# A change to a kernel

A Trainium2 kernel in raw Bass. Each change is traced through the code before it is run; then its result is given, and at the end why.

## The inputs

From the reference program:

~~~python
kernel_name = 'mk_vit_tower_d1_tok_img768_r4_ff21cc'
~~~

The reference program's inputs, by name, type and shape:

~~~text
x: float32 [32, 3, 96, 96]
L0_tok_ln_weight: float32 [3840]
L0_tok_ln_bias: float32 [3840]
L0_tok_proj_weight: float32 [192, 3840]
L0_tok_proj_bias: float32 [192]
L0_attn_time_decay: float32 [192]
L0_attn_time_first: float32 [192]
L0_attn_mix_k: float32 [192]
L0_attn_mix_v: float32 [192]
L0_attn_mix_r: float32 [192]
L0_attn_Wk: float32 [192, 192]
L0_attn_Wv: float32 [192, 192]
L0_attn_Wr: float32 [192, 192]
L0_attn_Wo: float32 [192, 192]
L0_ffn_gate_weight: float32 [16, 192]
L0_ffn_Wg: float32 [16, 768, 192]
L0_ffn_Wu: float32 [16, 768, 192]
L0_ffn_Wd: float32 [16, 192, 768]
L0_ffn_Ws_g: float32 [384, 192]
L0_ffn_Ws_u: float32 [384, 192]
L0_ffn_Ws_d: float32 [192, 384]
~~~

## The kernel

This version passes the check below. Parts that the changes do not touch are left out, as marked.

~~~python
import concourse.bass as bass
from concourse import mybir
from contextlib import ExitStack
B, CH, HW, PATCH = 32, 3, 96, 16
SEG = (HW // PATCH) ** 2
T = B * SEG
C = 192
CB = C - 128
PD = PATCH * PATCH * 5 * CH
WIN = CH * ((PATCH + 2) ** 2 - 4)
KC = 120
NJ = WIN // KC
NT = T // 128
NS = T // SEG + T // SEG // 2
SA = B
HT = T // 2
E, TOPK = 16, 2
CAP = -(-T // E * TOPK)
HC = CAP // 2
F = 4 * C
FM = F // 128
FS = F * 2 // 4
FSM = FS // 128
XR = C + E
FD = FM * C
WE = 2 * F + FD + F
WSH = 2 * FS + FSM * C + FS
GR = 2 * F + F
SLOTS = 4
SPLITS = 3
YO = 4
XSC = 256.0
WSC = 2048.0
ROUNDS = 15
UPPER = 7
NFULL = WIN // 128
SHORT = 3
ROWS = [128] * NFULL
ROWS.insert(SHORT, WIN - 128 * NFULL)
LN_EPS = 1e-5
NEG = -1e38
def vit_tower_kernel(nc, xwin, wshift, kconst, proj_b, chan, wattn, gate_t, wshared, wexp_gu, wexp_d, wexp_last, out):
# ... lines 43 to 47 left out
    ALU = mybir.AluOpType
    ACT = mybir.ActivationFunctionType
    AX = mybir.AxisListType
    ds = bass.ds
    ctx = ExitStack()
    with ctx:
        def sb(name, shape, dt=fp32):
            return ctx.enter_context(nc.sbuf_tensor(name, shape, dt))
        def sem(name):
            return ctx.enter_context(nc.semaphore(name))
        xrows = nc.dram_tensor("xrows", (T, XR), fp32).ap()
        SL = NS * (SEG + 1)
# ... lines 60 to 65 left out
        KCN = sb("KCN", [128, NJ, 11])
# ... lines 67 to 77 left out
        XW = sb("XW", [128, NT * C])
# ... lines 79 to 89 left out
        WA = sb("WA", [128, 8, C])
        WG = sb("WG", [128, 2, E])
        GZ = sb("GZ", [128, 2, 2, 2 * E])
        WS = sb("WS", [128, WSH])
        ring = sb("ring", [128, 4, WE])
        def slot(R, k):
            return R[:, k * SL:(k + 1) * SL].rearrange("p (s t) -> p s t", s=NS)
        def flat(R, k, n=NS * SEG):
            return R[:, k * SL:k * SL + n]
        xt, dx = flat(R2, 0), flat(R2, 1)
        WM = R2[:, 2 * SL:2 * SL + 8 * C].rearrange("p (m k x c) -> p m k x c", m=2, k=2, x=2)
# ... lines 101 to 107 left out
        yv = yy.rearrange("p (s t) -> p s t", s=NS)
        xt2 = R2[:, 0:2 * T].rearrange("p (k t) -> p k t", k=2)
        o_fs = 2 * T
        sgs = R2[:, o_fs:o_fs + 2 * 384].rearrange("p (b t) -> p b t", b=2)
# ... lines 112 to 120 left out
        def carve(n, dt=None):
            a = R1[:, o[0]:o[0] + n]
            o[0] += n
            return a if dt is None else a.bitcast(dt)
# ... lines 125 to 164 left out
        before = sb("before", [128, 128], bf16)
        tri = sb("tri", [128, 128])
        srow = sb("srow", [HC, 2, 128])
        ids = sb("ids", [HC, 16, 128], f16)
        bdig = sb("bdig", [HC, 18, E], f16)
# ... lines 170 to 173 left out
        ps = ctx.enter_context(nc.psum_tensor("ps", [128, 8, 512], fp32))
# ... lines 175 to 195 left out
        s_b1 = sem("s_b1")
        s_xt2 = sem("s_xt2")
        s_xu = sem("s_xu")
        s_hs = sem("s_hs")
        s_same = sem("s_same")
# ... lines 201 to 243 left out
        s_sc = sem("s_sc")
        s_st = sem("s_st")
        s_srow = sem("s_srow")
        s_rowd = sem("s_rowd")
        s_cnt = sem("s_cnt")
# ... lines 249 to 273 left out
        def units_of(b):
            return units[2 * b + 2:2 * b + 4]
        def digit(b):
            return float(4 ** ((UPPER if b < UPPER else ROUNDS) - 1 - b))
        def cand(b):
            return trial[:, b, :] if b in (0, UPPER) else cands[:, b % 2, :]
        def gate_round(c):
            return (3 * c + 2) // 2
        gap = {(3 * c + 2) // 2 + 1: c for c in range(3 * FSM)}
        parts = {"G": (0, 2 * F), "R": (2 * F, GR), "D": (GR, WE)}
        def tokcol(i):
            return i // 2, 256 * (i % 2)
# ... lines 286 to 290 left out
        def views(s0, s1):
            return (lambda x: x[:, s0:s1, :].rearrange("p s t -> p (s t)"), lambda x: x[:, s0:s1, 1:],
                    lambda x: x[:, s0:s1, 0:SEG])
        def sqcol(i):
            return (6, i) if i < ln_parts[0][1] else (4, 448 + i)
        def block_rows(d, j):
            n = 128 * NFULL
            return d[0:n].rearrange("(p j) w -> p j w", j=NFULL)[:, j - (j > SHORT), :] if j != SHORT else d[n:WIN]
        @block.sync
        def _(sp):
# ... lines 301 to 311 left out
            def weights(e, x):
                c0, c1 = parts[x]
                sp.dma_start(ring[:, e % SLOTS, c0:c1], wexp[x][e]).then_inc(s_we[x][e % SLOTS], 16)
            sp.wait_ge(s_y, 3)
            for e in range(2):
# ... lines 317 to 319 left out
            sp.dma_start(xrows.rearrange("(i p) c -> p i c", p=128)[:, :, 0:C], xn[:]).then_inc(s_rowd, 16)
            sp.wait_ge(s_srow, 1)
            byseg = xrows.rearrange("(s h p) c -> p h s c", s=8, h=2)
            for hh in range(2):
                sp.dma_start(byseg[:, hh, :, C:XR], srow[:, hh].rearrange("p (s e) -> p s e", e=E)).then_inc(s_rowd, 16)
            for e in range(2, SLOTS):
                for x in parts:
# ... lines 327 to 390 left out
            def gather(e):
                for hh in range(2):
                    g.indirect_dma_start(xg[e][:, hh, :], None, xrows,
                                         bass.IndirectOffsetOnAxis(idx[:, 2 * e + hh:2 * e + hh + 1], 0)).then_inc(s_xg[e], 16)
            def scatter(e):
                if e:
                    pool.wait_ge(s_add[0], e * 16)
                    pool.wait_ge(s_add[1], e * 16)
                for hh in range(2):
                    pool.wait_ge(s_yo, 2 * e + hh + 1)
                    g.indirect_dma_start(out, bass.IndirectOffsetOnAxis(idx[:, 2 * e + hh:2 * e + hh + 1], 0),
                                         yo[:, e % YO, hh, :], None, compute_op=ALU.add).then_inc(s_add[hh], 16)
# ... lines 403 to 410 left out
            for e in range(E):
                scatter(e)
                if e + 6 < E:
                    gather(e + 6)
            pool.wait_ge(s_add[0], 16 * E)
            pool.wait_ge(s_add[1], 16 * E)
        @block.scalar
        def _(act):
            a = nc.scalar
            a.preload_act_table_set("natural_log_exp_and_others")
            n = 128 * NFULL
            act.dma_start(chn[:], chan).then_inc(s_ch, 16)
            kf = kconst.rearrange("p j w -> (p j) w")
            act.dma_start(KCN[0:WIN - n, SHORT, :], kf[n:WIN]).then_inc(s_kl, 16)
            act.dma_start(KCN[:, SHORT + 1:NJ, :],
                          kf[0:n].rearrange("(p j) w -> p j w", j=NFULL)[:, SHORT:]).then_inc(s_kl, 16)
            act.dma_start(pbr[:], proj_b).then_inc(s_pb, 16)
            act.wait_ge(s_kc, 16)
            def first_shift(j):
                n = ROWS[j]
                act.wait_ge(s_ws[j], 16)
                if j == SHORT:
                    act.wait_ge(s_kl, 32)
                a.activation(Wc[0:n, j, 0:C], Ws[0:n, j, 0, :], ACT.Copy, scale=KCN[0:n, j, 0:1]).then_inc(s_wf, 1)
            first_shift(0)
            for j in range(NJ):
                if j + 1 < NJ:
                    first_shift(j + 1)
                if j == 1:
                    act.wait_ge(s_ch, 16)
                    a.activation(wdec[:], chn[:, :, 3], ACT.Exp).then_inc(s_w, 1)
                n = ROWS[j]
                act.wait_ge(s_xw[j], 16)
                if j >= 2:
                    act.wait_ge(s_sq, j - 1)
                a.activation(Xq[0:n, j % 2, :], Xs[0:n, j, :], ACT.Square).then_inc(s_xq, 1)
            act.wait_ge(s_wa, 16)
            act.wait_ge(s_om, 1)
            for w, m in enumerate((0, 2)):
                for k in range(2):
                    a.activation(WM[:, w, k, 0, :], WA[:, 4 * k + m, :], ACT.Copy, scale=chn[:, k, m:m + 1])
                    last = a.activation(WM[:, w, k, 1, :], WA[:, 4 * k + m, :], ACT.Copy, scale=onem[:, k, m:m + 1])
            last.then_inc(s_wm, 1)
            act.wait_ge(s_lb, 1)
            a.copy(bsum[:, 0, :], ps[:, 7, 0:C])
            a.copy(bsum[:, 1, :], ps[:, 5, 0:C]).then_inc(s_bs, 1)
            act.wait_ge(s_tok, 1)
            a.copy(csum[:, 0, :], ps[:, 5, 256:256 + C]).then_inc(s_cs, 1)
            a.copy(csum[:, 1, :], ps[:, 7, 256:256 + C]).then_inc(s_cs, 1)
            for n in range(2):
                act.wait_ge(s_tp[0], 4 * n + 4)
                a.copy(xt[:, 512 * n:512 * n + 512], ps[:, n, :])
            act.wait_ge(s_tp[0], NT)
            a.copy(xt[:, 1024:T], ps[:, 2, 0:128]).then_inc(s_xt[0], 1)
            act.wait_ge(s_pad, 2)
            def region(n):
                return ps[:, n % 8, 0:288].rearrange("p (s t) -> p s t", t=SEG)
            def keys_or_values(x, n0, n1):
                for n in range(n0, n1):
                    q = n % 6
                    act.wait_ge(s_proj, n + 1)
                    a.copy(x[:, 8 * q:8 * q + 8, 1:SEG + 1], region(n)).then_inc(s_ev, 1)
            def exponentials(k_):
                q, s0, s1 = groups[k_]
                for k, x in enumerate((aa, bb)):
                    act.wait_ge(s_arg, 2 * k_ + k + 1)
                    a.activation(x[:, s0:s1, 1:], x[:, s0:s1, 1:], ACT.Exp).then_inc(s_exp, 1)
            def logarithms(k_):
                q, s0, s1 = groups[k_]
                act.wait_ge(s_den, k_ + 1)
                a.activation(ld[:, s0:s1, 1:], den[:, s0:s1, 0:SEG], ACT.Ln).then_inc(s_ln, 1)
            def sigmoids(n, k_):
                q, s0, s1 = groups[k_]
                z = zz[:, s0:s1, 1:]
                act.wait_ge(s_zz, n + 1)
                a.activation(gg[:, s0:s1, 1:], z, ACT.Sigmoid, scale=-1.0).then_inc(s_sig, 1)
                a.activation(g1[:, s0:s1, 1:], z, ACT.Sigmoid).then_inc(s_sig, 1)
                a.activation(so[:, s0:s1, 1:], z, ACT.Sigmoid, scale=-1.0, bias=uw[:, q:q + 1]).then_inc(s_sig, 1)
            def receptance(n):
                for p in range(12 + 2 * n, 14 + 2 * n):
                    q = rorder[p - 12] % 6
                    act.wait_ge(s_proj, p + 1)
                    a.activation(er[:, 8 * q:8 * q + 8, 1:SEG + 1], region(rorder[p - 12]), ACT.Sigmoid).then_inc(s_ev, 1)
            keys_or_values(kp, 0, 2)
            exponentials(0)
            keys_or_values(kp, 2, 4)
            exponentials(1)
            keys_or_values(kp, 4, 6)
            keys_or_values(vv, 6, 8)
            logarithms(0)
            exponentials(2)
            for k in (1, 2):
                logarithms(k)
            for n, k_ in enumerate(second):
                sigmoids(n, k_)
                if n == 0:
                    keys_or_values(vv, 8, 12)
                receptance(n)
            def tokens_high(j):
                i0, i1 = ln_parts[j]
                act.wait_ge(s_xn[1], i1)
                a.activation(xhl[:, i0:i1, 0, :], xr[:, i0:i1, :], ACT.Copy, scale=XSC).then_inc(s_xh, 1)
            for n in range(2):
                tokens_high(n)
                act.wait_ge(s_tp[1], 4 * n + 4)
                a.copy(xt2[:, 0, 512 * n:512 * n + 512], ps[:, n, :]).then_inc(s_xt[1], 1)
            act.wait_ge(s_tp[1], NT)
            a.copy(xt2[:, 0, 1024:T], ps[:, 2, 0:128]).then_inc(s_xt[1], 1)
            act.wait_ge(s_sl, 1)
            a.activation(sc, ps[:, 6, 0:CAP], ACT.Sigmoid).then_inc(s_sc, 1)
            act.wait_ge(s_st, 1)
            a.copy(srow[:].rearrange("p h q -> p (h q)"), ps[0:HC, 6, 256:512]).then_inc(s_srow, 1)
            act.wait_ge(s_xt2, 3)
            for n in range(3):
                c0, c1 = 512 * n, min(T, 512 * n + 512)
                last = a.copy(xt2[64:128, 1, c0:c1], ps[0:64, 3 + n, 0:c1 - c0])
            last.then_inc(s_xu, 1)
            def high_part(e, x):
                c0, c1 = parts[x]
                act.wait_ge(s_we[x][e % SLOTS], 16 * (e // SLOTS + 1))
                a.activation(wsplit[:, e % SPLITS, 0, c0:c1], ring[:, e % SLOTS, c0:c1], ACT.Copy,
                             scale=WSC).then_inc(s_hi, 1)
            def high(e):
                for x in "GR":
                    high_part(e, x)
            def count_third(b):
                act.wait_ge(s_cand, b + 1)
                with nc.allow_low_precision(reason="whole numbers up to 144"):
                    a.activation(eq, af, ACT.Sign, bias=cand(b)[:, 4:5], accum_out=cnt[:, 2:3]).then_inc(s_ca, 1)
            third = {b: [c for c in gap.values() if gate_round(c) == b] for b in range(ROUNDS)}
            def shared_gate(c):
                act.wait_ge(s_gu, c + 1)
                if c >= 2:
                    act.wait_ge(s_hs, c - 1)
                a.activation(sgs[:, c % 2, :], ps[:, 2 * (c % 3), 0:384], ACT.Silu).then_inc(s_ssg, 1)
            for b in range(ROUNDS):
                count_third(b)
                for c in third[b]:
                    shared_gate(c)
            ahead = {1: (0, "G"), 2: (0, "R"), 3: (1, "G"), 4: (1, "R")}
            for i in range(NT):
                act.wait_ge(s_dn, i + 1)
                a.copy(h[:, i, :], ps[:, i % 2, 0:C]).then_inc(s_ysh, 1)
                if i in ahead:
                    high_part(*ahead[i])
            def xg_out(e):
                act.wait_ge(s_xgt, e + 1)
                a.copy(xgT[:, e % 2].rearrange("p x k t -> p k x t"),
                       ps[:, 4:6, 0:2 * CAP].rearrange("p k (x t) -> p k x t", x=2)).then_inc(s_xgs, 1)
            def y_out(e):
                act.wait_ge(s_ed, e + 1)
                a.copy(yT[:, e % 2, :], ps[:, 7, 0:2 * CAP]).then_inc(s_yts, 1)
            def gates(e, q):
                act.wait_ge(s_eu, 2 * e + q + 1)
                a.activation(sg[:, 3 * q:3 * q + 3, :], ps[:, q, 0:3 * CAP].rearrange("p (m t) -> p m t", m=3),
                             ACT.Silu, scale=1.0 / (XSC * WSC)).then_inc(s_sg, 1)
            xg_out(0)
            for e in range(E):
                gates(e, 0)
                if e + 2 < E:
                    high(e + 2)
                if e:
                    y_out(e - 1)
                if e + 1 < E:
                    xg_out(e + 1)
                gates(e, 1)
            y_out(E - 1)
        @block.vector
        def _(dve):
            v = nc.vector
            v.memset(first[:], 0.0).then_inc(s_first, 1)
            dve.wait_ge(s_first, 1)
            for gq in range(4):
                last = v.memset(first[32 * gq:32 * gq + 1, :], 1.0)
            last.then_inc(s_first, 1)
            dve.wait_ge(s_kc, 16)
            v.tensor_copy(Wc[:, 0:SHORT, C], KCN[:, 0:SHORT, 10])
            def shifts(j):
                n = ROWS[j]
                dve.wait_ge(s_wf, j + 1)
                if j == SHORT:
                    dve.wait_ge(s_kl, 32)
                    v.tensor_copy(Wc[0:n, j, C:C + 1], KCN[0:n, j, 10:11])
                    v.tensor_copy(Wc[:, j + 1:NJ, C], KCN[:, j + 1:NJ, 10])
                for s in range(1, 5):
                    if s > 1:
                        dve.wait_ge(s_acc, 3 * j + s - 1)
                    v.scalar_tensor_tensor(Wc[0:n, j, 0:C], Ws[0:n, j, s, :], KCN[0:n, j, s:s + 1], Wc[0:n, j, 0:C],
                                           ALU.mult, ALU.add).then_inc(s_acc if s < 4 else s_wc, 1)
            def squares_sum(j):
                n = ROWS[j]
                dve.wait_ge(s_xq, j + 1)
                if j == 0:
                    v.tensor_scalar(sqs, Xq[:, 0, :], KCN[:, 0, 10:11], None, ALU.mult).then_inc(s_sq, 1)
                else:
                    dve.wait_ge(s_sq, j)
                    v.scalar_tensor_tensor(sqs[0:n], Xq[0:n, j % 2, :], KCN[0:n, j, 10:11], sqs[0:n], ALU.mult,
                                           ALU.add).then_inc(s_sq, 1)
            shifts(0)
            for j in range(NJ):
                if j + 1 < NJ:
                    shifts(j + 1)
                squares_sum(j)
            v.memset(small[:], 0.0).then_inc(s_sgn, 1)
            v.memset(cnt[:, 3:4], 126.0)
            dve.wait_ge(s_sgn, 1)
            v.memset(small[:, 8:12], 1.0)
            v.memset(small[:, 12:13], -1.0).then_inc(s_sgn, 1)
            dve.wait_ge(s_ch, 16)
            v.tensor_scalar(onem[:], chn[:, :, 0:3], -1.0, 1.0, ALU.mult, ALU.add).then_inc(s_om, 1)
            v.tensor_scalar(mix1[:], chn[:, :, 0:3], -1.0, None, ALU.add).then_inc(s_om, 1)
            dve.wait_ge(s_w, 1)
            v.tensor_tensor(uw[:], chn[:, :, 4], wdec[:], ALU.subtract).then_inc(s_om, 1)
            dve.wait_ge(s_pad, 1)
            for q, (s0, s1) in enumerate(((0, SA), (SA, NS))):
                v.tensor_scalar(wp[:, s0:s1, 1:], wp[:, s0:s1, 1:], wdec[:, q:q + 1], None, ALU.subtract).then_inc(s_wp, 1)
            dve.wait_ge(s_const, 1)
            v.tensor_reduce(emask[:], ident[:].rearrange("p (a e) -> p e a", e=E), AX.X, ALU.add).then_inc(s_same, 1)
            v.tensor_reduce(rmask[:], ident[:].rearrange("p (h a e) -> p e h a", h=2, a=4), AX.X, ALU.add)
            v.tensor_reduce(amask[:], ident[:].rearrange("p (h a e) -> p a h e", h=2, a=4), AX.XY, ALU.add).then_inc(s_mask, 1)
            v.tensor_tensor(fold[:], ident[:, 0:64], ident[:, 64:128], ALU.add).then_inc(s_mask, 1)
            dve.wait_ge(s_same, 1)
            v.tensor_copy(same[:].rearrange("p (s e) -> p s e", e=E), emask[:].unsqueeze(1).to_broadcast([128, 8, E])).then_inc(s_same, 1)
            dve.wait_ge(s_same, 2)
            dve.wait_ge(s_const, 2)
            v.tensor_tensor(before[:], same[:], tri[:], ALU.mult).then_inc(s_mask, 1)
            def means(k):
                dve.wait_ge(s_tok, 2 + k)
                if k == 0:
                    v.tensor_scalar(nmu[:, 0:4].rearrange("p (a b) -> p a b", b=2),
                                    ps[:, 0:2, :].rearrange("p a (b c) -> p a b c", b=2)[:, :, :, C], -1.0 / PD, None,
                                    ALU.mult).then_inc(s_b, 1)
                else:
                    v.tensor_scalar(nmu[:, 4:8].rearrange("p (a b) -> p a b", b=2),
                                    ps[:, 2:4, :].rearrange("p a (b c) -> p a b c", b=2)[:, :, :, C], -1.0 / PD, None, ALU.mult)
                    v.tensor_scalar(nmu[:, 8:9], ps[:, 4, C:C + 1], -1.0 / PD, None, ALU.mult).then_inc(s_b, 1)
                i0, i1 = ln_parts[k]
                dve.wait_ge(s_b, 2 * k + 1)
                v.tensor_tensor(musq[:, i0:i1], nmu[:, i0:i1], nmu[:, i0:i1], ALU.mult).then_inc(s_b, 1)
                dve.wait_ge(s_b, 2 * k + 2)
                sb_, sc_ = sqcol(i0)
                v.scalar_tensor_tensor(ex2[:, i0:i1], ps[:, sb_, sc_:sc_ + i1 - i0], 1.0 / PD, musq[:, i0:i1], ALU.mult,
                                       ALU.subtract).then_inc(s_var[0], 1)
            def centre(k):
                if k == 0:
                    dve.wait_ge(s_cs, 2)
                for i in range(*ln_parts[k]):
                    b, c = tokcol(i)
                    v.scalar_tensor_tensor(h[:, i, :], csum[:, 0, :], nmu[:, i:i + 1], ps[:, b, c:c + C],
                                           ALU.mult, ALU.add).then_inc(s_h0, 1)
            def scaled(j):
                dve.wait_ge(s_rs[0], j + 1)
                for i in range(*ln_parts[j]):
                    dve.wait_ge(s_h0, i + 1)
                    v.scalar_tensor_tensor(h[:, i, :], h[:, i, :], rstd0[:, i:i + 1], csum[:, 1, :],
                                           ALU.mult, ALU.add).then_inc(s_scaled, 1)
# ... lines 667 to 671 left out
            def tile_stats(k, i):
                v.bn_stats(bst[:, i, :], h[:, i, :]).then_inc(s_bn, 1)
            def aggregate(k, i0, i1):
                for i in range(i0, i1):
                    dve.wait_ge(s_bn, NT * (k - 1) + i + 1)
                    last = v.bn_aggr(bag[:, i, :], bst[:, i, :])
                last.then_inc(s_var[k], 1)
            def normalise(k, r, j):
                dve.wait_ge(s_rs[k], j + 1)
                dve.wait_ge(s_var[k], j + 1)
                for i in range(*ln_parts[j]):
                    v.tensor_scalar(xn[:, i, :] if k == 1 else xr[:, i, 0:C], h[:, i, :], bag[:, i, 0:1], r[:, i:i + 1],
                                    ALU.subtract, ALU.mult).then_inc(s_xn[k - 1], 1)
# ... lines 685 to 707 left out
            dve.wait_ge(s_om, 2)
            for q, (c0, c1) in enumerate(((0, T), (T, T + HT))):
                v.scalar_tensor_tensor(xv[:, c0:c1], dx[:, c0:c1], mix1[:, q, 1:2], xt[:, c0:c1],
                                       ALU.mult, ALU.add).then_inc(s_mix, 1)
            u = [0]
            def done(ins):
                u[0] += 1
                ins.then_inc(s_v, 1)
                return u[0]
            def decays(k_):
                q, s0, s1 = groups[k_]
                fl, cur, prev = views(s0, s1)
                dve.wait_ge(s_ev, 2 * k_ + 2)
                n_mm = done(v.tensor_tensor_scan(fl(mm), fl(wp), fl(kp), NEG, ALU.add, ALU.max))
                dve.wait_ge(s_v, n_mm)
                n_zz = done(v.scalar_tensor_tensor(cur(zz), prev(mm), wp[:, s0, 1:2], cur(kp), ALU.add, ALU.subtract))
                dve.wait_ge(s_v, n_zz)
                v.tensor_scalar(cur(aa), cur(zz), 0.0, None, ALU.min).then_inc(s_arg, 1)
                v.tensor_scalar(cur(bb), cur(zz), -1.0, 0.0, ALU.mult, ALU.min).then_inc(s_arg, 1)
            def weights_sum(k_):
                q, s0, s1 = groups[k_]
                fl, cur, prev = views(s0, s1)
                dve.wait_ge(s_exp, 2 * k_ + 2)
                v.tensor_tensor_scan(fl(den), fl(aa), fl(bb), 0.0, ALU.mult, ALU.add).then_inc(s_den, 1)
            def odds(k_):
                q, s0, s1 = groups[k_]
                fl, cur, prev = views(s0, s1)
                dve.wait_ge(s_ln, k_ + 1)
                v.tensor_tensor(cur(zz), cur(zz), cur(ld), ALU.add).then_inc(s_zz, 1)
# ... lines 737 to 783 left out
            def tokens_rest(j):
                i0, i1 = ln_parts[j]
                dve.wait_ge(s_xh, j + 1)
                v.scalar_tensor_tensor(xhl[:, i0:i1, 1, :], xr[:, i0:i1, :], XSC, xhl[:, i0:i1, 0, :],
                                       ALU.mult, ALU.subtract).then_inc(s_xl16, 1)
            for n in range(2):
                dve.wait_ge(s_tp[1], 4 * n + 4)
                v.tensor_copy(xt2[0:64, 1, 512 * n:512 * n + 512], ps[0:64, 3 + n, :]).then_inc(s_xt2, 1)
                if n == 0:
                    tokens_rest(0)
            dve.wait_ge(s_tp[1], NT)
            v.tensor_copy(xt2[0:64, 1, 1024:T], ps[0:64, 5, 0:128]).then_inc(s_xt2, 1)
            tokens_rest(1)
            r = [0]
            def rs(ins):
                r[0] += 1
                ins.then_inc(s_r, 1)
                dve.wait_ge(s_r, r[0])
# ... lines 802 to 805 left out
            def upper_half():
                rs(v.tensor_scalar(ai, sc.bitcast(i32), 16, None, ALU.logical_shift_right))
                v.tensor_copy(y, ai).then_inc(s_cand, 1)
                dve.wait_ge(s_cand, 1)
            def lower_half():
                rs(v.tensor_scalar(ai, sc.bitcast(i32), 0xFFFF, None, ALU.bitwise_and))
                rs(v.tensor_copy(low16, ai))
            def within_upper():
                rs(v.tensor_scalar(y, y, cands[:, UPPER % 2, 0:1], 1.0, ALU.subtract, ALU.min))
                rs(v.tensor_scalar(y, y, -1.0, 65536.0, ALU.max, ALU.mult))
                v.tensor_tensor(y, y, low16, ALU.add).then_inc(s_cand, 1)
                dve.wait_ge(s_cand, UPPER + 1)
            def count(b):
                for c, to in enumerate((scr, gt)):
                    last = v.tensor_scalar(to, y, cand(b)[:, c + 1:c + 2], None, ALU.is_ge, ALU.add, accum_out=cnt[:, c:c + 1])
                last.then_inc(s_cnt, 1)
# ... lines 822 to 837 left out
            def shared_up(c):
                n, m = c // FSM, c % FSM
                dve.wait_ge(s_ssg, c + 1)
                v.tensor_tensor(hsT[:, n, m, :], ps[:, 2 * (c % 3) + 1, 0:384], sgs[:, c % 2, :], ALU.mult).then_inc(s_hs, 1)
            def rank_above():
                thr = cands[:, ROUNDS % 2, 0:1]
                v.tensor_scalar(gt, y, thr, None, ALU.is_gt, ALU.add, accum_out=cnt[:, 0:1])
                dve.wait_ge(s_ca, ROUNDS)
                v.tensor_scalar(eq, y, thr, None, ALU.is_equal, ALU.add, accum_out=cnt[:, 1:2]).then_inc(s_cnt, 1)
                dve.wait_ge(s_cnt, ROUNDS + 1)
                rs(v.tensor_tensor_scan(cum, zc, eq, 0.0, ALU.mult, ALU.add))
            def rank_chosen():
                dve.wait_ge(s_rp, 1)
                rs(v.tensor_scalar(small[:, 0:1], ps[:, 7, 260:261], -1.0, float(CAP), ALU.mult, ALU.add))
                rs(v.scalar_tensor_tensor(eq, cum, small[:, 0:1], eq, ALU.is_le, ALU.mult))
                rs(v.tensor_tensor_scan(cum, gt, eq, 0.0, ALU.add, ALU.add))
                v.tensor_copy(cnt[:, 0:1], cum[:, CAP - 1:CAP]).then_inc(s_cnt, 1)
                rs(v.tensor_tensor(gt, gt, eq, ALU.add))
            def place():
                dve.wait_ge(s_rp, 2)
                rs(v.tensor_copy(small[:, 2:3], ps[:, 7, 262:263]))
                rs(v.scalar_tensor_tensor(slt, cum, small[:, 2:3], gt, ALU.add, ALU.mult))
                rs(v.tensor_scalar(ai, slt, 1.0 / 18, -9.5 / 18, ALU.mult, ALU.add))
                rs(v.tensor_copy(af, ai))
                v.scalar_tensor_tensor(bf, af, -18.0, slt, ALU.mult, ALU.add).then_inc(s_cnt, 1)
# ... lines 863 to 885 left out
            for hh in range(2):
                g8 = slice(8 * hh, 8 * hh + 8)
                v.tensor_tensor(B1[:, g8, :].rearrange("p g (b e) -> p g b e", e=E),
                                digit[:, 1, g8].unsqueeze(2).to_broadcast([HC, 8, 18, E]),
                                bdig[:].unsqueeze(1).to_broadcast([HC, 8, 18, E]), ALU.is_equal).then_inc(s_b1, 1)
            dve.wait_ge(s_rp, 4)
            dve.wait_ge(s_mask, 3)
            rs(v.tensor_tensor(Ld.rearrange("p (b e) -> p b e", e=E), ps[:, 6, 0:E * 18].rearrange("p (b e) -> p b e", e=E),
                               emask[:].unsqueeze(1).to_broadcast([128, 18, E]), ALU.mult))
            rs(v.tensor_reduce(L1, Ld.rearrange("p (b e) -> p b e", e=E), AX.X, ALU.add))
            v.tensor_tensor(Lr.rearrange("p (a b) -> p a b", a=4), L1.unsqueeze(1).to_broadcast([128, 4, 18]),
                            amask[:].unsqueeze(2).to_broadcast([128, 4, 18]), ALU.mult).then_inc(s_cnt, 1)
            dve.wait_ge(s_rp, 5)
            v.tensor_copy(idx[:], ps[0:HC, 7, 320:320 + 2 * E]).then_inc(s_idx, 1)
            def outputs(e):
                dve.wait_ge(s_yt, e + 1)
                if e >= YO:
                    dve.wait_ge(s_add[0], (e - YO + 1) * 16)
                    dve.wait_ge(s_add[1], (e - YO + 1) * 16)
                for hh in range(2):
                    v.tensor_scalar(yo[:, e % YO, hh, :], ps[0:HC, 6, 256 * hh:256 * hh + C],
                                    xg[e][:, hh, C + e:C + e + 1], None, ALU.mult).then_inc(s_yo, 1)
            def low(e, x):
                c0, c1 = parts[x]
                dve.wait_ge(s_hi, 2 * e + 1 + (x == "R"))
                v.scalar_tensor_tensor(wsplit[:, e % SPLITS, 1, c0:c1], ring[:, e % SLOTS, c0:c1], WSC,
                                       wsplit[:, e % SPLITS, 0, c0:c1], ALU.mult, ALU.subtract).then_inc(s_lo, 1)
            def hidden(e, q):
                dve.wait_ge(s_sg, 2 * e + q + 1)
                if e >= 2:
                    dve.wait_ge(s_ed, e - 1)
                v.scalar_tensor_tensor(hT[:, e % 2, 3 * q:3 * q + 3, :], ps[:, 2 + q, 0:3 * CAP].rearrange("p (m t) -> p m t", m=3),
                                       1.0 / (XSC * WSC), sg[:, 3 * q:3 * q + 3, :], ALU.mult, ALU.mult).then_inc(s_h, 1)
            dve.wait_ge(s_go, 1)
            for x in "GR":
                low(0, x)
            for x in "GR":
                low(1, x)
            for e in range(E):
                hidden(e, 0)
                if 0 < e < E - 1:
                    for x in "GR":
                        low(e + 1, x)
                if e:
                    outputs(e - 1)
                hidden(e, 1)
            outputs(E - 1)
        @block.tensor
        def _(pe):
            t = nc.tensor
            pe.wait_ge(s_ones, 1)
            fill = ones[:].bitcast(bf16)
            def keep_busy(bank, n):
                for _ in range(n):
                    t.matmul(ps[:, bank, 0:256], fill[:, 0:128], fill, start=True, stop=True)
            keep_busy(6, 20)
            pe.wait_ge(s_kc, 16)
            sums = [0, 0]
            def row_sum(w, lhs, rhs, total):
                gq = sums[w] % 4
                last = t.matmul(ps[32 * gq:32 * gq + 32, 7 - 2 * w, 0:C], lhs, rhs, start=(sums[w] < 4),
                                stop=(sums[w] >= total - 4), skip_group_check=True)
                sums[w] += 1
                return last
            def bias_sums(j):
                n = ROWS[j]
                pe.wait_ge(s_ws[j], 16)
                for s in range(5):
                    row_sum(0, KCN[0:n, j, 5 + s:6 + s].to_broadcast([n, 32]), Ws[0:n, j, s, :], 5 * NJ)
            def weight_sums(j):
                n = ROWS[j]
                pe.wait_ge(s_wc, j + 1)
                return row_sum(1, ones[0:n, 0:32], Wc[0:n, j, 0:C], NJ)
            def main(j, i):
                b, c = tokcol(i)
                t.matmul(ps[:, b, c:c + C + 1], Xs[0:ROWS[j], j, 128 * i:128 * i + 128], Wc[0:ROWS[j], j, :],
                         start=(j == 0 and c == 0), stop=(j == NJ - 1), skip_group_check=True)
            def channel_sums():
                pe.wait_ge(s_bs, 1)
                pe.wait_ge(s_first, 2)
                pe.wait_ge(s_pb, 16)
                t.matmul(ps[:, 5, 256:256 + C], first[:], bsum[:, 1, :], start=True, stop=True, skip_group_check=True)
                t.matmul(ps[:, 7, 256:256 + C], first[:], bsum[:, 0, :], start=True, stop=False, skip_group_check=True)
                t.matmul(ps[:, 7, 256:256 + C], ones[0:1, :], pbr[0:1, :], start=False, stop=True,
                         skip_group_check=True).then_inc(s_tok, 1)
            bias_sums(0)
            for s in range(1, 4):
                pe.wait_ge(s_acc, s)
                keep_busy(6, 3)
            for j in range(NJ):
                n = ROWS[j]
                pe.wait_ge(s_wc, j + 1)
                if j == SHORT:
                    pe.wait_ge(s_kl, 32)
                if j % 2:
                    for k in range(j, min(j + 2, NJ)):
                        bias_sums(k)
                    weight_sums(j - 1)
                    last = weight_sums(j)
                if j == NJ - 1:
                    last.then_inc(s_lb, 1)
                pe.wait_ge(s_xw[j], 16)
                if j < NJ - 2:
                    for i in range(NT):
                        main(j, i)
            pe.wait_ge(s_sq, NJ)
            for i0, i1 in ln_parts:
                for i in range(i0, i1):
                    for j in (NJ - 2, NJ - 1):
                        main(j, i)
                    if i == 2:
                        channel_sums()
                    sb_, sc_ = sqcol(i)
                    last = t.matmul(ps[:, sb_, sc_:sc_ + 1], sqs[:, 128 * i:128 * i + 128], ones[:, 0:1],
                                    start=(i == 0), stop=True, skip_group_check=True)
                last.then_inc(s_tok, 1)
            for k in range(4, NT):
                pe.wait_ge(s_h0, k + 1)
                keep_busy(5, 2)
            for i0, i1 in ln_parts:
                for i in range(i0, i1):
                    pe.wait_ge(s_scaled, i + 1)
                    keep_busy(5, 2)
                for i in range(i0, i1):
                    pe.wait_ge(s_bn, i + 1)
                    keep_busy(5, 2)
            keep_busy(5, 6)
            for i in range(NT):
                if i == 0:
                    pe.wait_ge(s_const, 1)
                pe.wait_ge(s_xn[0], i + 1)
                t.transpose(ps[:, i // 4, 128 * (i % 4):128 * (i % 4) + 128], xn[:, i, 0:128], ident[:])
                last = t.transpose(ps[0:64, 3 + i // 4, 128 * (i % 4):128 * (i % 4) + 128], xn[:, i, 128:C], ident[:])
                last.then_inc(s_tp[0], 1)
            keep_busy(7, 6)
            pe.wait_ge(s_wm, 1)
            pe.wait_ge(s_xt[0], 1)
            def by_segment(x):
                return x.rearrange("p (s t) -> p s t", t=SEG)
            def terms(m, o_, p0, p1, c0, c1, c):
                if m == 1:
                    return [(o_, WA[p0:p1, 1 if p1 - p0 == 128 else 5, c0:c1], xv[p0:p1, c:c + 288])]
                W = WM[p0:p1, m // 2, 0 if p1 - p0 == 128 else 1]
                x = xt[p0:p1, c:c + 288]
                return [(o_, W[:, 0, c0:c1], x),
                        (by_segment(o_)[:, :, 1:], W[:, 1, c0:c1], by_segment(x)[:, :, 0:SEG - 1])]
            def products(ts, begin, end):
                for y, (o_, w_, x) in enumerate(ts):
                    last = t.matmul(o_, w_, x, start=(begin and y == 0), stop=(end and y == len(ts) - 1),
                                    skip_group_check=True)
                return last
            for p, n in enumerate(tuple(range(0, 12, 2)) + rorder[::2]):
                m, q = n // 6, n % 6
                if n >= 8:
                    pe.wait_ge(s_ev, n - 6)
                if p == 3:
                    pe.wait_ge(s_mix, 4)
                low, high = ps[:, n % 8, 0:288], ps[:, n % 8 + 1, 0:288]
                if q < 4:
                    hf = q // 2
                    for k, o_ in enumerate((low, high)):
                        products(terms(m, o_, 0, 128, 0, 128, 288 * (q + k)), True, False)
                    if p == 0:
                        pe.wait_ge(s_xl, 1)
                    for k, o_ in enumerate((low, high)):
                        products(terms(m, o_, 64 * hf, 64 * hf + 64, 0, 128, T + 288 * k), False, True).then_inc(s_proj, 1)
                else:
                    for k, o_ in enumerate((low, high)):
                        for hf in range(2):
                            products(terms(m, o_[64 * hf:64 * hf + 64], 0, 128, 128, C, HT * hf + 288 * k), True, False)
                        for hf in range(2):
                            last = products(terms(m, o_[64 * hf:64 * hf + 64], 64 * hf, 64 * hf + 64, 128, C, T + 288 * k),
                                            False, True)
                        last.then_inc(s_proj, 1)
            pe.wait_ge(s_ev, 18)
            def main_channels(i, first):
                b, c = tokcol(i)
                return t.matmul(ps[:, b, c:c + C], yA[:, 128 * i:128 * i + 128], WA[:, 3, :],
                                start=(first and c == 0), stop=not first, skip_group_check=True)
            whole = HT // 128
            pe.wait_ge(s_y, 1)
            for i in range(whole):
                main_channels(i, True)
            pe.wait_ge(s_y, 2)
            for i in range(NT):
                b, c = tokcol(i)
                pieces = ([(0, 128, 0, 128 * i)] if i < 4 else [(0, 64, 0, 512), (64, 128, 64, 0)] if i == 4
                          else [(0, 128, 64, 128 * i - HT)])
                for p0, p1, k0, c0 in pieces:
                    last = t.matmul(ps[p0:p1, b, c:c + C], yB[k0:k0 + 64, c0:c0 + p1 - p0], WA[k0:k0 + 64, 7, :],
                                    start=(i >= whole and c == 0), stop=(i < whole), skip_group_check=True)
                if i < whole:
                    last.then_inc(s_at, 1)
            pe.wait_ge(s_y, 3)
            for i in range(whole, NT):
                main_channels(i, False).then_inc(s_at, 1)
            for i in range(4, NT):
                pe.wait_ge(s_res, i + 1)
                keep_busy(7, 2)
                pe.wait_ge(s_bn, NT + i + 1)
                keep_busy(7, 2)
            pe.wait_ge(s_var[2], 2)
            keep_busy(7, 2)
            for i in range(NT):
                pe.wait_ge(s_xn[1], i + 1)
                c = 128 * (i % 4)
                t.transpose(ps[:, i // 4, c:c + 128], xr[:, i, 0:128], ident[:])
                t.transpose(ps[0:64, 3 + i // 4, c:c + 128], xr[:, i, 128:C], ident[:]).then_inc(s_tp[1], 1)
            pe.wait_ge(s_gz, 1)
            for w, (k1, done) in enumerate(((128, s_xt[1]), (64, s_xt2))):
                for s in (0, 2, 4, 6, 1, 3, 5, 7):
                    o_ = ps[32 * (s // 2):32 * (s // 2) + 32, 6, 0:CAP]
                    pe.wait_ge(done, (CAP * (s + 1) - 1) // 512 + 1)
                    last = t.matmul(o_, GZ[0:k1, w, s % 2, :], xt2[0:k1, w, CAP * s:CAP * s + CAP],
                                    start=(w == 0 and s % 2 == 0), stop=(w == 1 and s % 2 == 1), skip_group_check=True)
            last.then_inc(s_sl, 1)
            pe.wait_ge(s_wsh, 16)
            def hidden_unit(c, part):
                n, m = c // FSM, c % FSM
                xc = slice(384 * n, 384 * n + 384)
                gate, up_ = ps[:, 2 * (c % 3), 0:384], ps[:, 2 * (c % 3) + 1, 0:384]
                if part == 0:
                    if c >= 3:
                        pe.wait_ge(s_hs, c - 2)
                    t.matmul(gate, WS[:, 128 * m:128 * m + 128], xt2[:, 0, xc], start=True, stop=False)
                elif part == 1:
                    t.matmul(up_, WS[:, FS + 128 * m:FS + 128 * m + 128], xt2[:, 0, xc], start=True, stop=False)
                else:
                    c0 = 2 * FS + FSM * C + 128 * m
                    if c == 0:
                        pe.wait_ge(s_xu, 1)
                    t.matmul(gate, WS[0:64, c0:c0 + 128], xt2[0:64, 1, xc], start=False, stop=True)
                    t.matmul(up_, WS[64:128, c0:c0 + 128], xt2[64:128, 1, xc], start=False, stop=True).then_inc(s_gu, 1)
            def shared_out(i):
                n, k = i // 3, i % 3
                pe.wait_ge(s_hs, FSM * (n + 1))
                if i >= 2:
                    pe.wait_ge(s_ysh, i - 1)
                for m in range(FSM):
                    c = 2 * FS + C * m
                    t.matmul(ps[:, i % 2, 0:C], hsT[:, n, m, 128 * k:128 * k + 128], WS[:, c:c + C], start=(m == 0), stop=False)
                t.matmul(ps[:, i % 2, 0:C], ident[:], h[:, i, :], start=False, stop=True).then_inc(s_dn, 1)
            def total(b):
                pe.wait_ge(s_cnt, b + 1)
                pe.wait_ge(s_ca, b + 1)
                t.matmul(ps[:, 7, 256:259], same[:], cnt[:, 0:3], start=True, stop=False, skip_group_check=True)
                t.matmul(ps[:, 7, 258:259], same[:], cnt[:, 3:4], start=False, stop=True,
                         skip_group_check=True).then_inc(s_tot, 1)
            def above():
                pe.wait_ge(s_cnt, ROUNDS + 1)
                t.matmul(ps[:, 7, 260:261], same[:], cnt[:, 0:1], start=True, stop=False)
                t.matmul(ps[:, 7, 260:261], before[:], cnt[:, 1:2], start=False, stop=True).then_inc(s_rp, 1)
            for c, part in units[0:2]:
                hidden_unit(c, part)
            pe.wait_ge(s_sc, 1)
            for hh in range(2):
                last = t.transpose(ps[0:HC, 6, 256 + 128 * hh:256 + 128 * hh + 128], sc[:, HC * hh:HC * hh + HC], ident[:])
            last.then_inc(s_st, 1)
            pe.wait_ge(s_mask, 3)
            for b in range(ROUNDS):
                total(b)
                for c, part in units_of(b):
                    hidden_unit(c, part)
                if b >= ROUNDS - 2:
                    pe.wait_ge(s_hs, 7)
                    shared_out(b - ROUNDS + 2)
            above()
            pe.wait_ge(s_cnt, ROUNDS + 2)
            t.matmul(ps[:, 7, 262:263], before[:], cnt[:, 0:1], start=True, stop=True).then_inc(s_rp, 1)
            shared_out(2)
            pe.wait_ge(s_cnt, ROUNDS + 3)
            for d, x in enumerate((af, bf)):
                for hh in range(2):
                    last = t.transpose(ps[0:HC, 6, 256 * d + 128 * hh:256 * d + 128 * hh + 128],
                                       x[:, HC * hh:HC * hh + HC], ident[:])
            last.then_inc(s_rp, 1)
            for i in range(3, 6):
                shared_out(i)
            for g_ in range(16):
                pe.wait_ge(s_a1, 1)
                pe.wait_ge(s_b1, g_ // 8 + 1)
                last = t.matmul(ps[:, 6, 0:E * 18], A1[:, g_, :], B1[:, g_, :], start=(g_ == 0), stop=(g_ == 15))
            last.then_inc(s_rp, 1)
            pe.wait_ge(s_hs, 9)
            keep_busy(2, 8)
            pe.wait_ge(s_cnt, ROUNDS + 4)
            t.matmul(ps[0:HC, 7, 320:320 + 2 * E], Lr, rmask[:].rearrange("p e h -> p (e h)"), start=True,
                     stop=True).then_inc(s_rp, 1)
            for i in range(6, NT):
                shared_out(i)
            def xg_in(e):
                pe.wait_ge(s_xg[e], 32)
                for hh in range(2):
                    rows16 = xg[e][:, hh, 0:C].bitcast(f16)
                    for x in range(2):
                        o_ = CAP * x + HC * hh
                        t.matmul(ps[:, 4, o_:o_ + HC], rows16[:, C * x:C * x + 128], id16[:], start=True, stop=True)
                for hh in range(2):
                    rows16 = xg[e][:, hh, 0:C].bitcast(f16)
                    for x in range(2):
                        o_ = CAP * x + HC * hh
                        for p in (0, 64):
                            last = t.matmul(ps[p:p + 64, 5, o_:o_ + HC], rows16[:, C * x + 128:C * x + C], id16[:],
                                            start=True, stop=True)
                last.then_inc(s_xgt, 1)
            def up(e, q):
                W = wsplit[:, e % SPLITS]
                if q == 0:
                    pe.wait_ge(s_lo, 2 * e + 2)
                    pe.wait_ge(s_xgs, e + 1)
                if e:
                    pe.wait_ge(s_h, 2 * (e - 1) + q + 1)
                x = xgT[:, e % 2]
                terms = ((0, 0), (0, 1), (1, 0))
                for u in range(2):
                    if e and q and u:
                        rows(e - 1)
                    for m in range(3):
                        c = F * u + 128 * (3 * q + m)
                        for y, (wx, xx) in enumerate(terms):
                            t.matmul(ps[:, 2 * u + q, CAP * m:CAP * m + CAP], W[:, wx, c:c + 128], x[:, xx, 0, :],
                                     start=(m == 0 and y == 0), stop=False, skip_group_check=True)
                for m in range(3):
                    c = 2 * F + 128 * (3 * q + m)
                    for y, (wx, xx) in enumerate(terms):
                        for u in range(2):
                            p = 64 * u
                            last = t.matmul(ps[:, 2 * u + q, CAP * m:CAP * m + CAP], W[p:p + 64, wx, c:c + 128],
                                            x[p:p + 64, xx, 1, :], start=False, stop=(y == 2), skip_group_check=True)
                last.then_inc(s_eu, 1)
            def down(e):
                W = ring[:, e % SLOTS, :]
                pe.wait_ge(s_we["D"][e % SLOTS], 16 * (e // SLOTS + 1))
                pe.wait_ge(s_h, 2 * e + 1)
                if e:
                    pe.wait_ge(s_yts, e)
                for m in range(FM):
                    if m == FM // 2:
                        pe.wait_ge(s_h, 2 * e + 2)
                    c = GR + C * m
                    t.matmul(ps[:, 7, 0:CAP], W[:, c:c + 128], hT[:, e % 2, m, :], start=(m == 0), stop=(m == FM - 1),
# ... lines 1227 to 1233 left out
            def rows(e):
                pe.wait_ge(s_yts, e + 1)
                if e:
                    pe.wait_ge(s_yo, 2 * e)
                for hh in range(2):
                    c, o_ = HC * hh, 256 * hh
                    t.transpose(ps[0:HC, 6, o_:o_ + 128], yT[:, e % 2, c:c + HC], ident[:])
                    last = t.matmul(ps[0:HC, 6, o_ + 128:o_ + C], yT[:, e % 2, CAP + c:CAP + c + HC], fold[:], start=True, stop=True)
                last.then_inc(s_yt, 1)
# ... lines 1243 to 1254 left out
def kernel(**inputs):
# ... lines 1256 to 1271 left out
    def in_window(a):
        w = a.reshape(PATCH, PATCH, 5, CH, -1)
        full = _np.zeros((5, CH, W2, W2, w.shape[-1]), a.dtype)
        for s, (r, c) in enumerate(places):
            full[s, :, r:r + PATCH, c:c + PATCH] = w[:, :, s].transpose(2, 0, 1, 3)
        return full[:, pc, pr, pw].reshape(5, NJ, KC, -1).transpose(2, 1, 0, 3)
# ... lines 1278 to 1291 left out
    def ffn(g, u, d):
        g, u, d = (_np.swapaxes(x, -1, -2) for x in (g, u, d))
        d = d.reshape(d.shape[:-2] + (-1, 128, C))
        d = _np.swapaxes(d, -3, -2).reshape(d.shape[:-3] + (128, -1))
        low = _np.concatenate([g[..., 128:, :], u[..., 128:, :]], axis=-2)
        return _np.concatenate([g[..., :128, :], u[..., :128, :], d, low], axis=-1)
# ... lines 1298 to 1304 left out
    for name, a in given.items():
        a = _np.ascontiguousarray(a)
        arrays[f"in_{name}"] = a
        args.append(nc.dram_tensor(f"in_{name}", a.shape, _mybir.dt.from_np(a.dtype), kind="ExternalInput").ap())
    args.append(nc.dram_tensor("out_h", (T, C), _mybir.dt.float32, kind="ExternalOutput").ap())
# ... lines 1310 to 1313 left out
~~~

## The check

Each version is built for the chip and then run in the instruction-level simulator with its race detector on. The run must end, and the outputs must be finite and agree with the reference within bounds. A version can fail by a data race, a semaphore race, a deadlock, NaN or inf, wrong values, a read of memory that it has not written, or a refusal by the build. The simulator fills memory that was never written with NaN and refuses most reads of bytes that still belong to an earlier tile.

## Change 1, to the kernel above

~~~diff
--- before.py
+++ after.py
@@ -518,13 +518,13 @@
             a.copy(xt2[:, 0, 1024:T], ps[:, 2, 0:128]).then_inc(s_xt[1], 1)
             act.wait_ge(s_sl, 1)
             a.activation(sc, ps[:, 6, 0:CAP], ACT.Sigmoid).then_inc(s_sc, 1)
-            act.wait_ge(s_st, 1)
-            a.copy(srow[:].rearrange("p h q -> p (h q)"), ps[0:HC, 6, 256:512]).then_inc(s_srow, 1)
-            act.wait_ge(s_xt2, 3)
-            for n in range(3):
+            def other_half(n):
+                act.wait_ge(s_xt2, n + 1)
                 c0, c1 = 512 * n, min(T, 512 * n + 512)
-                last = a.copy(xt2[64:128, 1, c0:c1], ps[0:64, 3 + n, 0:c1 - c0])
-            last.then_inc(s_xu, 1)
+                a.copy(xt2[64:128, 1, c0:c1], ps[0:64, 3 + n, 0:c1 - c0]).then_inc(s_xu, 1)
+            def score_rows():
+                act.wait_ge(s_st, 1)
+                a.copy(srow[:].rearrange("p h q -> p (h q)"), ps[0:HC, 6, 256:512]).then_inc(s_srow, 1)
             def high_part(e, x):
                 c0, c1 = parts[x]
                 act.wait_ge(s_we[x][e % SLOTS], 16 * (e // SLOTS + 1))
@@ -543,10 +543,19 @@
                 if c >= 2:
                     act.wait_ge(s_hs, c - 1)
                 a.activation(sgs[:, c % 2, :], ps[:, 2 * (c % 3), 0:384], ACT.Silu).then_inc(s_ssg, 1)
+            other_half(0)
             for b in range(ROUNDS):
                 count_third(b)
+                if b == 0:
+                    a.preload_act_table_set("silu_and_others")
+                if b == 1:
+                    other_half(1)
                 for c in third[b]:
                     shared_gate(c)
+                if b == 1:
+                    score_rows()
+                if b == 2:
+                    other_half(2)
             ahead = {1: (0, "G"), 2: (0, "R"), 3: (1, "G"), 4: (1, "R")}
             for i in range(NT):
                 act.wait_ge(s_dn, i + 1)
@@ -993,7 +1002,7 @@
                 for i in range(i0, i1):
                     for j in (NJ - 2, NJ - 1):
                         main(j, i)
-                    if i == 2:
+                    if i == 3:
                         channel_sums()
                     sb_, sc_ = sqcol(i)
                     last = t.matmul(ps[:, sb_, sc_:sc_ + 1], sqs[:, 128 * i:128 * i + 128], ones[:, 0:1],
@@ -1112,8 +1121,8 @@
                     t.matmul(up_, WS[:, FS + 128 * m:FS + 128 * m + 128], xt2[:, 0, xc], start=True, stop=False)
                 else:
                     c0 = 2 * FS + FSM * C + 128 * m
-                    if c == 0:
-                        pe.wait_ge(s_xu, 1)
+                    if m == 0:
+                        pe.wait_ge(s_xu, n + 1)
                     t.matmul(gate, WS[0:64, c0:c0 + 128], xt2[0:64, 1, xc], start=False, stop=True)
                     t.matmul(up_, WS[64:128, c0:c0 + 128], xt2[64:128, 1, xc], start=False, stop=True).then_inc(s_gu, 1)
             def shared_out(i):
~~~

### Trace

**1. The diff.**
- ACT, before the rounds: the `s_st` wait and the `srow` copy move into `score_rows()`. The three copies from PSUM banks 3, 4, 5 into `xt2[64:128, 1]` become `other_half(n)`, each incrementing `s_xu`.
- ACT, round loop: `other_half(0)` runs before it. Round 0 adds a table preload. Round 1 adds `other_half(1)` before its gates and `score_rows()` after. Round 2 adds `other_half(2)` after its gates.
- PE: `channel_sums()` moves from i == 2 to i == 3 (banks 5 and 7, `s_tok`).
- PE: in part 2, `wait_ge(s_xu, 1)` at c == 0 becomes `wait_ge(s_xu, n + 1)` at m == 0.

**2. Constants.** T = 1152, NT = 9, CAP = 144, FSM = 3. Units are pairs (c, part), with c from 0 to 8. Before the rounds PE runs `units[0:2]`; round b runs `units[2b+2:2b+4]`. The lines defining `units` are left out. `gate_round(c) = (3c+2)//2` uses the number 3c + 2, which is the index of (c, 2) in the plain order with parts 0, 1, 2 for each c. The printed waits fit that order: (0,2) at index 2 is in round 0, with its gate in round 1; (1,2) at index 5 is in round 1, with its gate in round 2.

**3. Does `s_xu` cover the `xt2` columns read?** `other_half` fills columns 0:512, 512:1024, 1024:1152. Part 2 reads 384n to 384n + 384. For n = 0 that is 0:384, with a wait for 1. For n = 1 it is 384:768, with a wait for 2. For n = 2 it is 768:1152, with a wait for 3. The values m = 1 and 2 follow m = 0 on PE, so the wait at m == 0 holds for them. The read after write is covered.

**4. Can the waits close a cycle?** `other_half(0)` needs `s_xt2` 1, which comes from DVE after the transposes. (0,2) needs `s_xu` 1, incremented before ACT's first count. `shared_gate(0)` in ACT round 1 needs `s_gu` 1, from PE round 0. `score_rows()` needs `s_st`, which PE gives before `total(0)`. (3,2) is at index 11, round 4, and needs `s_xu` 2 from ACT round 1. (6,2) is at index 20, round 9, and needs 3 from ACT round 2. No cycle appears.

**5. The banks that `other_half` reads.** The old single `s_xu` increment followed all three reads, and the old wait at (0,2) therefore also kept PE off banks 3, 4 and 5. The new wait at (0,2) asks only for 1. PE's writes go to bank 2*(c%3) for the gate and 2*(c%3)+1 for up, so each bank needs its own check.
- Bank 3 is first written by (1,1), index 4, round 1. PE has already passed `s_xu` 1 at (0,2), so `other_half(0)` has finished reading. Ordered.
- Bank 4 is first written by (2,0), index 6, round 2. `total(2)` precedes it and has `pe.wait_ge(s_ca, b + 1)`, that is 3. ACT's third count follows `other_half(1)` on the same strict FIFO engine, whose `last.then_inc` pattern counts on completion in that order. Ordered.

**6. Bank 5.** Its first new write is (2,1), index 7, also in round 2:
`t.matmul(up_, WS[:, FS + 128 * m:...], xt2[:, 0, xc], start=True, stop=False)` with `up_` = `ps[:, 5, 0:384]`. The remaining read is `other_half(2)`:
`a.copy(xt2[64:128, 1, c0:c1], ps[0:64, 3 + n, 0:c1 - c0])`, that is `ps[0:64, 5, 0:128]`. What holds PE back?
- ACT in round 2 issues `count_third(2)` (raising `s_ca` to 3), then `shared_gate(1)`, then `other_half(2)`.
- PE in round 2 waits for `s_cnt` 3 and `s_ca` 3, runs two small matmuls in bank 7, then (2,0), then (2,1).
- `hidden_unit` waits on `s_hs` only for c >= 3; part 1 has no wait at all. The first `s_xu` wait above 1 is at c = 3, round 4. `s_ca` 3 fires before `other_half(2)` is issued. `s_cnt` 3 comes from DVE's count, which waits on nothing after that read.

So PE can write bank 5 while ACT is still in the 384-column Silu or the copy itself. The footprints meet in partitions 0:64, columns 0:128. With `start=True` the transposed tokens are overwritten, so a late copy would also carry wrong values into `xt2`. The Trainium skill's PSUM page says that a TensorE write and a ScalarE read in one bank and quadrant must be kept apart by a semaphore, or the chip raises a collision. Nothing printed orders the pair.

**7. How far does this rest on unseen `units`?** Only an order with (2,1) at index 8 or later would put `total(3)` and its `s_ca` 4 in between. The index 3c + 2 in `gate_round` points to plain order, but the definition is not printed.

**8. Is `score_rows()` safe so late?** It reads bank 6, columns 256:512. PE next writes bank 6 with the `af`/`bf` transposes after the last round. Those come after `total(14)` and `s_ca` 15, which is later than the copy on ACT. The store on SP still waits for `s_srow` 1. The count writing `eq` can now run before the `sc` transposes end; the carving of these names is left out, so an overlap cannot be judged. The copy itself is closed by `s_ca`.

**9. `channel_sums()` at i == 3.** `means(0)` writes `nmu[:, 0:4]`, so the first part is 0 to 4 and i == 3 lies in it. `s_tok` still goes to 1 at the sums, then 2 at the end of the part. Main tiles use columns 0:193 and 256:449 of banks 0 to 3 and 0:193 of bank 4; the squares use bank 6, or bank 4 from column 452. The `start=True` clears touch only banks 5 and 7, whose sums were copied out under `s_bs`. No loss.

**10. The preload.** `silu_and_others` is a set name the Trainium skill does not list. Silu, Sign and Copy run after it. The skill says cheap functions fill every set and the back end places needed loads. Nothing printed shows a refusal.

**11. Weighing.** Semaphore counts, columns and banks 3, 4 and 6 close. The replacement of one `s_xu` increment by three removes the protection of bank 5, and under plain unit order PE's (2,1) write is unordered with ACT's `other_half(2)` read. The race detector is expected to report this in round 2, before any output comparison. The doubt left is the unseen order of `units`.

Verdict before the run: it fails with a data race (chance of passing: 23 in 100).

### Result

The version failed with a data race.

~~~text
PsumBankConflict: PSUM bank conflict (core 0): Activation READ(ps) and the earlier PE WRITE(ps) both use PSUM bank 5, partitions 0-31, and nothing orders them: the earlier instruction is PE instruction #410 and engine Activation is only synchronized with PE instructions through #406.
Prior Instruction I-2369 :  PE Matmult out=[dt.float32@ps_set+2560:[[4096, 128], [1, 384]]] in=[dt.float32@R2_set:[[8880, 128], [1, 384]], dt.float32@WS_set+640:[[1728, 128], [1, 128]]] start_tensor_calc=True stop_tensor_calc=False tile_size=(128, 128) tile_position=(0, 0) 
Current Instruction I-727 : ACT TensorCopy wait:S[s_xt2]>=3 out=[dt.float32@R2_set+570496:[[8880, 64], [1, 128]]] in=[dt.float32@ps_set+2560:[[4096, 64], [1, 128]]]  update:S[s_xu]++1
~~~

## Trying a fix

Step 6 found it: PE #410 is (2,1), since `WS_set+640` is `FS + 128 * 2`; I-727 is `other_half(2)` reading bank 5. The copy must finish before `s_ca` reaches 3. Moving it into ACT's round 1 supplies that through `total(2)`, as for bank 4.

~~~diff
--- before.py
+++ after.py
@@ -555,5 +555,4 @@
                 if b == 1:
                     score_rows()
-                if b == 2:
                     other_half(2)
             ahead = {1: (0, "G"), 2: (0, "R"), 3: (1, "G"), 4: (1, "R")}
~~~

ACT now finishes the bank 5 copy before `count_third(2)`, and PE waits for `s_ca` 3 in `total(2)` before (2,1). `s_xt2` 3 depends on no round, so no cycle appears, and `s_xu` still ends at 3. Banks 3 and 4 keep their order. A later fault could still have been hidden, most likely in left-out lines or in the values after the table preload, but the counts and the late score copy close on the printed lines. Chance of passing: 88 in 100.

The patched version passed the check.

The pass bears out the order that the move supplies in the simulator; the patched version was not run on a chip. The patch cures the fault and gives up only running this copy after `count_third(2)` and `shared_gate(1)`. The cause's "must" is too strong: `pe.wait_ge(s_xu, 3)` before (2,1) would also do. `WS_set+640` gives only m = 2; `R2_set` without an offset adds n = 0. That `total(2)` precedes (2,1) rests on the left-out `units`.

## Why change 1 failed

The deciding rule is in the message and on the Trainium skill's PSUM page: a TensorE write and a ScalarE read of one bank and quadrant need a semaphore between them. Before the change, the single `s_xu` increment came after all three copies, and PE waited for it at c == 0, part 2. On a chip an overlap raises a collision and can corrupt the copied tokens.

The trace in hindsight. Step 6 decided it. Steps 2, 3, 4, 5, 6 and 7 rested on the left-out definition of `units`. ACT's last wait on PE before the read is `s_gu` 2, likely raised by #406; the two matmuls of `total(2)` and the one of (2,0) then make (2,1) #410, which fits plain order. The report that the pair is unordered also rules out the case of step 7, in which (2,1) comes after `total(3)`. Step 9 inferred the left-out `ln_parts` from `nmu[:, 0:4]`. The pass of the patched version settles, for the simulator's check, the preload of step 10, the moved `channel_sums()` and the late `score_rows()`, all of which it keeps. No second fault showed.

To carry over. When one semaphore increment after several PSUM reads is split into one per read, list the next writer of each bank and find the wait that now covers it. A wait that guards the copied data need not guard the bank it came from.
